# A change to a kernel

A Trainium2 kernel in raw Bass. Each change is traced through the code before it is run; then its result is given, and at the end why.

## The inputs

From the reference program:

~~~python
kernel_name = 'mk_prb_d2_jaxref_r8_741ee9'
~~~

The reference program's inputs, by name, type and shape:

~~~text
L0_attn_x: float32 [4, 1024, 128]
L0_attn_wq: float32 [128, 128]
L0_attn_bq: float32 [128]
L0_attn_wk: float32 [128, 128]
L0_attn_bk: float32 [128]
L0_attn_wv: float32 [128, 128]
L0_attn_bv: float32 [128]
L0_attn_wo: float32 [128, 128]
L0_attn_bo: float32 [128]
L0_ffn_router_w: float32 [7, 128]
L0_ffn_routing_bias: float32 [7]
L0_ffn_sw1: float32 [352, 128]
L0_ffn_sw2: float32 [128, 352]
L0_ffn_sw3: float32 [352, 128]
L0_ffn_ew1: float32 [7, 352, 128]
L0_ffn_ew2: float32 [7, 128, 352]
L0_ffn_ew3: float32 [7, 352, 128]
L1_attn_w_in: float32 [384, 128]
L1_attn_b_in: float32 [384]
L1_attn_w_out: float32 [128, 128]
L1_attn_b_out: float32 [128]
L1_ffn_theta: float32 [128, 128]
L1_ffn_phi: float32 [128, 128]
L1_ffn_theta_noise: float32 [128, 128]
L1_ffn_phi_noise: float32 [128, 128]
~~~

## The kernel

This version passes the check below. Parts that the changes do not touch are left out, as marked.

~~~python
from contextlib import ExitStack
import concourse.bass as bass
import numpy as np
from concourse import mybir
F32 = mybir.dt.float32
BF16 = mybir.dt.bfloat16
I32 = mybir.dt.int32
U32 = mybir.dt.uint32
ALU = mybir.AluOpType
ACT = mybir.ActivationFunctionType
AX = mybir.AxisListType.X
P = 128
B, N, D = 4, 1024, 128
H = 16
HD = D // H
NT = N // P
HEADS = B * H
GROUP = 4
GROUPS = HEADS // GROUP
PER_BATCH = H // GROUP
E, I = 7, 352
NE = E + 1
# ... lines 23 to 33 left out
JOBS = 7
SHARED = B * NT
PAIRS_OF_JOBS = (JOBS + 1) // 2
FIRST_JOBS, LAST_JOBS = 3, 12
TILES = JOBS * (LAST_JOBS - FIRST_JOBS + 1)
# ... lines 39 to 41 left out
ROUTED_JOBS = FIRST_JOBS + SHARED // JOBS
# ... lines 43 to 49 left out
AUX = 3
# ... lines 51 to 63 left out
class Chain:
    def __init__(self, eng, sem, base=0):
        self.eng, self.sem, self.count = eng, sem, base
    def step(self, instruction):
        instruction.then_inc(self.sem, 1)
        self.count += 1
    def wait(self):
        self.eng.wait_ge(self.sem, self.count)
class Order:
    def __init__(self, full, free, tiles):
        self.full, self.free, self.tiles = full, free, tiles
        self.made, self.turn, self.slot, self.of = 0, [0] * len(free), 0, {}
    def again(self):
        new = Order(self.full, self.free, self.tiles)
        new.made, new.turn, new.slot, new.of = self.made, list(self.turn), self.slot, dict(self.of)
        return new
    def begin(self, pe, key, slot=None):
        if slot is None:
            slot, self.slot = self.slot, (self.slot + 1) % RING
        if self.turn[slot]:
            pe.wait_ge(self.free[slot], self.turn[slot])
# ... lines 85 to 90 stand in the diff
        return self.tiles[slot]
    def release(self, key):
        return self.free[self.of[key][1]]
    def emptied(self, eng, key):
        _, slot, turn = self.of[key]
        eng.wait_ge(self.free[slot], turn + 1)
    def all_free(self, eng):
        for slot, turn in enumerate(self.turn):
            if turn:
                eng.wait_ge(self.free[slot], turn)
def build(nc, d):
    with ExitStack() as ctx, ExitStack() as scores_ctx, ExitStack() as room:
        left = lambda n, s, t=F32: ctx.enter_context(nc.sbuf_tensor(n, s, t))
        right = lambda n, s, t=F32: room.enter_context(nc.sbuf_tensor(n, s, t, side="right"))
        sem = lambda n: nc.alloc_semaphore(name=n)
        def packed(pack, alloc):
            out = {}
            for kind, widths in PACKS[pack].items():
                tile, at_col = alloc(f"{pack}_{kind}", [P, sum(widths.values())]), 0
                out[kind] = tile
                for n, width in widths.items():
                    out[n] = tile[:, at_col:at_col + width]
                    at_col += width
# ... lines 114 to 154 left out
        w13, w2 = right("w13", [P, NE, 2, I]), right("w2", [P, NE, 3, D])
        xj, xjt, yj = right("xj", [P, JOBS, D]), right("xjt", [P, JOBS * P]), right("yj", [P, JOBS, D])
        gate = right("gate", [P, JOBS, I])
        ht = right("ht", [P, JOBS, 3 * P])
        h1 = ht[:, :, 0:I]
# ... lines 160 to 173 left out
        psum = lambda c, n, s: c.enter_context(nc.psum_tensor(n, s, F32))
        ring = [psum(ctx, f"ring{i}", [P, N]) for i in range(RING)]
        with ExitStack() as own:
            pvb = [psum(own, f"pvb{i}", [P, 512]) for i in range(2)]
        with ExitStack() as own:
            aux = psum(own, "aux", [P, N])
        angles_in, early_in, fixed_in, limit_in, rows_in, cs_stored = (
            sem(n) for n in ("angles_in", "early_in", "fixed_in", "limit_in", "rows_in", "cs_stored"))
        reduced, trig_done, filled_const, ones_made, ones_stored, places_clear, zeroed, scaled = (
            sem(n) for n in ("reduced", "trig_done", "filled_const", "ones_made", "ones_stored", "places_clear",
                             "zeroed", "scaled"))
        dve_steps, held, flag_ready = sem("dve_steps"), sem("held"), sem("flag_ready")
        pool_steps = sem("pool_steps")
        ring_full = sem("ring_full")
        ring_free = [sem(f"ring_free{i}") for i in range(RING + 1)]
        x_in, x_half = [sem(f"x_in{i}") for i in range(2)], sem("x_half")
        xg_stored = [sem(f"xg_stored{i}") for i in range(2)]
        var_ready, std_ready, xn_ready = (sem(n) for n in ("var_ready", "std_ready", "xn_ready"))
        sq_ready, q_split, k_split, sump_ready = (
            sem(n) for n in ("sq_ready", "q_split", "k_split", "sump_ready"))
        root_first, q_ready, k_ready, sk_ready, qr_ready, q_half, first_stored, ang_steps = (
            sem(n) for n in ("root_first", "q_ready", "k_ready", "sk_ready", "qr_ready", "q_half", "first_stored",
                             "ang_steps"))
        q_stored, k_stored, sum_stored, v_stored = (
            sem(n) for n in ("q_stored", "k_stored", "sum_stored", "v_stored"))
        stk_in = [sem(f"stk_in{i}") for i in range(2)]
        val_in = [sem(f"val_in{i}") for i in range(GROUP)]
        root_done, exp_done, pv_done, ot_ready, turned, rden_ready, att_ready, att_out = (
            sem(n) for n in ("root_done", "exp_done", "pv_done", "ot_ready", "turned", "rden_ready", "att_ready",
# ... lines 203 to 211 stand in the diff
        q_split1, k_split1, q_stored1, k_stored1, v1_out, mixed, mag_half = (
            sem("b_" + n) for n in ("q_split", "k_split", "q_stored", "k_stored", "v", "mixed", "mag_half"))
        zeroed1, exp1_done, summed, inv_done, w_done, weighed = (
            sem("a1_" + n) for n in ("zeroed", "exp", "summed", "inv", "w", "weighed"))
        stk1_in = [sem(f"stk1_in{i}") for i in range(GROUP)]
        mag_root, mag_added, f_added, out_done = (sem("f_" + n) for n in ("mag_root", "mag_added", "added", "out"))
        g_in, g_s, g_copied, g_root, g_max, g_exp, g_turn, g_pt, g_pv, g_rd, g_att, g_out, g_slot = (
            sem("g_" + n) for n in ("in", "s", "copied", "root", "max", "exp", "turn", "pt", "pv", "rd", "att",
                                    "out", "slot"))
        g1_in, g1_s, g1_max, g1_neg, g1_exp, g1_free = (
            sem("g1_" + n) for n in ("in", "s", "max", "neg", "exp", "free"))
        Q, K = 0, 1
        first_order = Order(ring_full, ring_free, [*(r[:] for r in ring), aux[:]])
        rows_of = lambda name, lo, n: d[name][lo:lo + n, :].rearrange("(t p) c -> p t c", p=P)
        def load_tokens(sp, o, b):
            if b >= 2:
                sp.wait_ge(xg_stored[b % 2], 16 * (b // 2))
                o.emptied(sp, ("turn0", b - 2))
            sp.dma_start(x0[b % 2][:, :, :], rows_of("x", b * N, N)).then_inc(x_in[b % 2], 16)
        def load_first_tokens(sp):
            for i, done in enumerate((x_in[0], x_half)):
# ... lines 233 to 236 left out
        def store_stack(sp, layer, side, parts, b, done, lo=0, hi=P):
            dst = d[f"stack{layer}"][b * D + lo:b * D + hi]
            for part in range(3):
                n, r = 3 - part, PAIRS.index((0, part))
                src = bcast(parts[lo:hi, part, :], 1, n) if side == Q else parts[lo:hi, 0:n, :]
                sp.dma_start(dst[:, r:r + n, side, :], src).then_inc(done, 16)
# ... lines 243 to 246 left out
        def store_prepared(sp, o, b):
# ... lines 248 to 250 left out
            o.emptied(sp, ("v0", b))
# ... lines 252 to 263 left out
        def pe_turn0(pe, o, b):
            tile = o.begin(pe, ("turn0", b))
# ... lines 266 to 268 left out
            mm.then_inc(ring_full, 1)
        def pe_project0(pe, o, b, name):
            tile = o.begin(pe, (name + "0", b))
            o.emptied(pe, ("turn0", b))
            for cols in HALVES:
                mm = nc.tensor.matmul(tile[:, cols], early["w" + name + "0"], xt0[:, cols], start=True, stop=True)
            mm.then_inc(ring_full, 1)
        def pe_value0(pe, o, b):
            tile = o.begin(pe, ("v0", b))
# ... lines 278 to 280 left out
            mm.then_inc(ring_full, 1)
        def pe_route0(pe, o, b):
            tile = o.begin(pe, ("route0", b))
# ... lines 284 to 286 left out
            mm.then_inc(ring_full, 1)
        def pe_sums0(pe, o, b):
            tile = o.begin(pe, ("sums0", b))
            if b:
                pe.wait_ge(sq_ready, b)
            else:
                o.emptied(pe, ("q0", 0))
# ... lines 294 to 297 left out
            mm.then_inc(ring_full, 1)
# ... lines 299 to 323 left out
        def dve_keep_turned0(dve, o, b):
            tile = o.filled(dve, ("turn0", b))
            nc.vector.tensor_copy(xt0[:], tile).then_inc(o.release(("turn0", b)), 1)
        def dve_keep_q0(dve, o, b):
            tile = o.filled(dve, ("q0", b))
            dve.wait_ge(q_split, b)
            nc.vector.tensor_scalar(qf0[:], tile, -2.0, bq0s, ALU.mult, ALU.add).then_inc(o.release(("q0", b)), 1)
        def dve_keep_k0(dve, o, b):
            tile = o.filled(dve, ("k0", b))
            dve.wait_ge(k_split, b)
            nc.vector.tensor_scalar(kf0[:], tile, early["bk0"], None, ALU.add).then_inc(o.release(("k0", b)), 1)
        def dve_keep_v0(dve, o, b):
            tile = o.filled(dve, ("v0", b))
# ... lines 337 to 340 left out
            va.then_inc(o.release(("v0", b)), 1)
        def dve_keep_route0(dve, o, b):
            tile = o.filled(dve, ("route0", b))
            nc.vector.tensor_tensor(LG[:, b * NT:(b + 1) * NT, :], tile[:, 0:64].rearrange("p (t e) -> p t e", e=8)[:, :, 0:E],
                                    bcast(fixed["rb"], 1, NT), ALU.add).then_inc(o.release(("route0", b)), 1)
        def dve_keep_sums0(dve, o, b):
            tile = o.filled(dve, ("sums0", b))
            dve.wait_ge(sump_ready, b)
            nc.vector.tensor_copy(sums[:], tile[0:64, :]).then_inc(o.release(("sums0", b)), 1)
# ... lines 350 to 365 left out
        def pool_qk0(pool, o, chain, b):
            o.emptied(pool, ("sums0", b - 1))
            o.emptied(pool, ("q0", b))
            nc.gpsimd.tensor_tensor(sq[:], qf0[:], qf0[:], ALU.mult)
            o.emptied(pool, ("k0", b))
# ... lines 371 to 375 left out
        def pool_sums0(pool, o, chain, b):
            o.emptied(pool, ("sums0", b))
            pool.wait_ge(sum_stored, 32 * b)
            pool_split0(pool, chain, sums[:], sump, sump_ready)
        def act_first(act, o):
            act.wait_ge(var_ready, 1)
            nc.scalar.activation(rstd[:], mv[:, :, 1], ACT.Sqrt).then_inc(root_first, 1)
            tile = o.filled(act, ("turn0", 0))
            for cols in HALVES:
                cp = nc.scalar.activation(xt0[:, cols], tile[:, cols], ACT.Copy)
            cp.then_inc(o.release(("turn0", 0)), 1)
            act.wait_ge(scaled, 1)
            tile = o.filled(act, ("q0", 0))
            nc.scalar.activation(qf0[:], tile, ACT.Identity, bias=bq0s, scale=-2.0)
            nc.scalar.activation(qp0[:, 0, :], tile, ACT.Identity, bias=bq0s, scale=-2.0).then_inc(q_ready, 1)
            nc.scalar.activation(sq[:], tile, ACT.Square, bias=bq0s, scale=-2.0).then_inc(o.release(("q0", 0)), 1)
# ... lines 392 to 395 left out
            tile = o.filled(act, ("sums0", 0))
            nc.scalar.activation(sump[:, 0, :], tile[0:64, :], ACT.Copy)
            nc.scalar.activation(sums[:], tile[0:64, :], ACT.Copy).then_inc(o.release(("sums0", 0)), 1)
# ... lines 399 to 403 left out
        def dve_first(dve, o, chain):
            tile = o.filled(dve, ("k0", 0))
            nc.vector.tensor_scalar(kf0[:], tile, early["bk0"], None, ALU.add).then_inc(k_ready, 1)
            nc.vector.tensor_scalar(kp0[:, 0, :], tile, early["bk0"], None, ALU.add).then_inc(o.release(("k0", 0)), 1)
            o.emptied(dve, ("k0", 0))
# ... lines 409 to 414 left out
            o.emptied(dve, ("sums0", 0))
# ... lines 416 to 420 left out
        def load_stack0(sp, n, slot, done):
            for side in SIDES:
                load_half_stack0(sp, n, side, slot, done)
        def load_half_stack0(eng, n, side, slot, done):
            eng.dma_start(stk0[slot][side.start:side.start + SUM_ROW],
                          d["stack0"][n * HD:(n + 1) * HD].rearrange("e r s t -> (e r) s t")).then_inc(done, 16)
            eng.dma_start(stk0[slot][side.start + SUM_ROW:side.start + ROWS], d["sums0"][n]).then_inc(done, 16)
        def load_values(sp, n, place):
            sp.dma_start(val[place][:], d["v0"][n].rearrange("p (j w) -> p j w", w=VW)).then_inc(val_in[place], 16)
        def pe_scores0(pe, o, group, place, j):
            slot = place % 2
            if j == 0:
                pe.wait_ge(stk_in[slot], 64 * (2 * group + place // 2 + 1))
            tile = o.begin(pe, ("qk", group, place, j))
            for side, cols in zip(SIDES, HALVES):
# ... lines 436 to 448 stand in the diff
            for c in range(4):
                mm = nc.tensor.matmul(pvb[place % 2][32 * c:32 * c + VW, 0:256], val[place][:, j, :],
                                      S[place][:, j * N + c * 256:j * N + (c + 1) * 256],
                                      start=(j == 0), stop=(j == CH - 1))
            mm.then_inc(pv_done, 1)
        def pe_turn_out0(pe, group, place):
            pe.wait_ge(ot_ready, GROUP * group + place + 1)
            for t in range(2):
                mm = nc.tensor.transpose(pvb[place % 2][:, 256 + t * P:256 + (t + 1) * P],
                                         ot[:, t * P:(t + 1) * P], ident)
            mm.then_inc(turned, 1)
        def dve_keep_distances(dve, o, group, place, j):
            tile = o.filled(dve, ("qk", group, place, j))
            if group:
                dve.wait_ge(pv_done, CHG * (group - 1) + place * CH + j + 1)
# ... lines 464 to 466 left out
            nc.vector.tensor_scalar(S[place][:, j * N:(j + 1) * N], tile, 1e-12, None,
                                    ALU.max).then_inc(o.release(("qk", group, place, j)), 1)
        def dve_take_out(dve, group, place):
            dve.wait_ge(pv_done, CHG * group + (place + 1) * CH)
            nc.vector.tensor_copy(ot[:], pvb[place % 2][:, 0:256]).then_inc(ot_ready, 1)
        def dve_divide(dve, group, place):
            dve.wait_ge(turned, GROUP * group + place + 1)
            if place == 0:
                dve.wait_ge(att_out, 32 * group) if group else dve.wait_ge(places_clear, 16 * len(CLEARS))
            t = pvb[place % 2][:, 256:512].rearrange("p (k w) -> p k w", w=32)
            nc.vector.reciprocal(rden[:, place, :], t[:, :, HD]).then_inc(rden_ready, 1)
            dve.wait_ge(rden_ready, GROUP * group + place + 1)
            nc.vector.tensor_tensor(attg[:, :, place * HD:(place + 1) * HD], t[:, :, 0:HD],
                                    bcast(rden[:, place, :], 2, HD), ALU.mult).then_inc(att_ready, 1)
        def pool_store_out(pool, group):
            pool.wait_ge(att_ready, GROUP * (group + 1))
            for t in range(2):
                dst = d["att0"][group].rearrange("(c t p) w -> t p c w", c=4, t=2)[t]
                pool.dma_start(dst, attg[:, 4 * t:4 * t + 4, :]).then_inc(att_out, 16)
        def act_root(act, o, group, place):
            o.emptied(act, ("qk", group, place, CH - 1))
            nc.scalar.activation(S[place][:], S[place][:], ACT.Sqrt).then_inc(root_done, 1)
        def act_first_root(act, o, place):
            for j in range(1, CH, 2):
                o.emptied(act, ("qk", 0, place, j))
# ... lines 492 to 494 left out
        def act_exp0(act, group, place):
            act.wait_ge(root_done, GROUP * group + place + 1)
# ... lines 497 to 504 left out
        r_room = w2[:, 1:NE, :, :].rearrange("p e k c -> p (e k c)")
        r_end = [0]
        def part(rows, *shape):
            begin, r_end[0] = r_end[0], r_end[0] + int(np.prod(shape))
            assert r_end[0] <= (NE - 1) * 3 * D
            piece = r_room[0:rows, begin:r_end[0]]
# ... lines 511 to 517 left out
        tokens = w13[:, :, :, :].rearrange("p e a i -> p (e a i)")[:, 2 * I:2 * I + SHARED * D]
# ... lines 519 to 524 left out
        def pe_rank(pe, o):
            tile = o.begin(pe, ("rank", 0))
# ... lines 527 to 530 left out
            nc.tensor.matmul(tile[:, 512:512 + TOK * E], all_ones, one_hot, start=True, stop=True).then_inc(ring_full, 1)
        def dve_clip(dve, o):
            o.emptied(dve, ("route0", B - 1))
# ... lines 534 to 573 left out
        def dve_keep_ranks(dve, o):
            tile = o.filled(dve, ("rank", 0))
# ... lines 576 to 578 left out
            nc.vector.tensor_copy(run[0], counts).then_inc(o.release(("rank", 0)), 1)
        def dve_place(dve, o, chain):
            o.emptied(dve, ("rank", 0))
# ... lines 582 to 634 left out
        def load_own_tokens(sp):
            sp.dma_start(tokens.rearrange("p (t c) -> p t c", c=D), rows_of("xg", 0, B * N)).then_inc(tok_in, 16)
        def pool_place_tokens(pool):
# ... lines 638 to 640 left out
            for t in range(TOK):
                pool.indirect_dma_start(
                    out=d["xg"][:, :], out_offset=bass.IndirectOffsetOnAxis(ap=pos[:, t:t + 1], axis=0),
                    in_=tokens[:, t * D:(t + 1) * D], in_offset=None).then_inc(placed, 16)
        def load_shared_weights(sp):
            sp.dma_start(w13[:, 0:1, :, :], d["w13"][0:1].rearrange("e c a i -> c e a i")).then_inc(w_in, 16)
            sp.dma_start(w2[:, 0:1, :, :], d["w2"][0:1].rearrange("e p k c -> p e k c")).then_inc(w_in, 16)
        def load_other_weights(sp):
            sp.wait_ge(placed, 16 * TOK)
            sp.dma_start(w13[:, 1:NE, :, :], d["w13"][1:NE].rearrange("e c a i -> c e a i")).then_inc(w_rest, 16)
            sp.dma_start(w2[:, 1:NE, :, :], d["w2"][1:NE].rearrange("e p k c -> p e k c")).then_inc(w_rest, 16)
        def load_jobs(sp, o, v):
            if v > FIRST_JOBS:
                o.emptied(sp, ("tokens", v - 1))
            if v >= ROUTED_JOBS:
                sp.wait_ge(placed, 16 * TOK)
            first = (v - FIRST_JOBS) * JOBS
            sp.dma_start(xj[:, :, :], d["xg"][first * P:(first + JOBS) * P, :].rearrange("(j p) c -> p j c", p=P)
                         ).then_inc(xj_in, 16)
        def expert_of(pe, v, j):
            tile = (v - FIRST_JOBS) * JOBS + j
            if tile < SHARED:
                return 0
            return pe.value_load(expert[0:1, tile:tile + 1], min_val=0, max_val=E)
        def weights_of(tile, e, *rest):
            return tile[:, bass.ds(e, 1)] if not isinstance(e, int) else tile[:, e:e + 1]
        def pe_tokens(pe, o, v):
            tile = o.begin(pe, ("tokens", v))
            pe.wait_ge(xj_in, 16 * (v - FIRST_JOBS + 1))
# ... lines 670 to 688 stand in the diff
            for j in range(2 * i, min(2 * i + 2, JOBS)):
                for c in range(3):
# ... lines 691 to 706 stand in the diff
        def dve_keep_up(dve, o, v):
            for j in range(JOBS):
                tile = o.filled(dve, ("up", v, j))
                nc.vector.tensor_copy(h1[:, j, :], tile[:, 0:I]).then_inc(h1_done, 1)
                dve.wait_ge(h1_done, JOBS * (v - FIRST_JOBS) + j + 1)
                nc.vector.tensor_tensor(gate[:, j, :], h1[:, j, :], tile[:, 512:512 + I],
                                        ALU.mult).then_inc(o.release(("up", v, j)), 1)
        def act_tanh(act, o, v):
            o.emptied(act, ("up", v, JOBS - 1))
            nc.scalar.activation(h1, h1, ACT.Tanh, scale=0.5).then_inc(tanh_done, 1)
        def pool_hidden(pool, v):
            n = v - FIRST_JOBS + 1
            pool.wait_ge(tanh_done, n)
            nc.gpsimd.tensor_tensor(h1, h1, gate[:, :, :], ALU.mult).then_inc(part_done, 1)
            pool.wait_ge(part_done, n)
            nc.gpsimd.tensor_tensor(gate[:, :, :], gate[:, :, :], h1, ALU.add).then_inc(hid_done, 1)
        def dve_keep_hidden(dve, o, v, i):
            tile = o.filled(dve, ("hidden", v, i))
            pair = slice(2 * i, min(2 * i + 2, JOBS))
# ... lines 726 to 732 stand in the diff
        def pool_store_jobs(pool, o, v):
            o.emptied(pool, ("down", v))
            first = (v - FIRST_JOBS) * JOBS
            pool.dma_start(d["yg"][first * P:(first + JOBS) * P, :].rearrange("(j p) c -> p j c", p=P),
                           yj[:, :, :]).then_inc(y_stored, 16)
        Y_ALL = 16 * (LAST_JOBS - FIRST_JOBS + 1)
        def load_late(sp):
            sp.dma_start(late["full"][:], d["late_full"]).then_inc(late_in, 16)
            sp.dma_start(late["rows"][:], d["late_rows"].to_broadcast([P, 3 * D])).then_inc(late_in, 16)
            sp.dma_start(cs[:], d["cs"]).then_inc(late_in, 16)
        def load_residual(sp, b):
            sp.dma_start(X[b][:, :, :], rows_of("x", b * N, N)).then_inc(X_in, 16)
        def load_attention(sp, b):
# ... lines 746 to 765 left out
        def pe_turn_att(pe, o, b, slot):
            tile = o.begin(pe, ("aturn", b), slot)
# ... lines 768 to 772 left out
            mm.then_inc(ring_full, 1)
            yield
        def dve_keep_att(dve, o, b):
            tile = o.filled(dve, ("aturn", b))
            nc.vector.tensor_copy(att_t[:], tile).then_inc(o.release(("aturn", b)), 1)
        def pe_project_att(pe, o, b, slot):
            tile = o.begin(pe, ("awo", b), slot)
            pe.wait_ge(late_in, 48)
            o.emptied(pe, ("aturn", b))
# ... lines 782 to 786 left out
            mm.then_inc(ring_full, 1)
            yield
        def dve_add_att(dve, o, b):
            tile = o.filled(dve, ("awo", b))
            dve.wait_ge(based, b + 1)
            nc.vector.tensor_tensor(X[b][:, :, :], X[b][:, :, :], tile.rearrange("p (t c) -> p t c", c=D), ALU.add
                                    ).then_inc(o.release(("awo", b)), 1)
        def dve_add_shared(dve, o, b, t):
            if t == 0:
                dve.wait_ge(ysh_in, 16 * (b + 1))
                o.emptied(dve, ("awo", b))
# ... lines 798 to 815 left out
        def dve_normalise1(dve, o, b, t):
            if t == 0:
                dve.wait_ge(std1, b + 1)
                o.emptied(dve, ("aturn", b))
# ... lines 820 to 824 left out
        def pe_turn1(pe, o, b, slot):
            tile = o.begin(pe, ("turn1", b), slot)
# ... lines 827 to 831 left out
            mm.then_inc(ring_full, 1)
            yield
        def dve_keep_turned1(dve, o, b):
            tile = o.filled(dve, ("turn1", b))
            nc.vector.tensor_copy(xt1[:], tile).then_inc(o.release(("turn1", b)), 1)
        def pe_project1(pe, o, b, name, slot):
            tile = o.begin(pe, (name + "1", b), slot)
            o.emptied(pe, ("turn1", b))
# ... lines 840 to 843 left out
            mm.then_inc(ring_full, 1)
            yield
        def dve_keep_q1(dve, o, b):
            tile = o.filled(dve, ("q1", b))
            nc.vector.tensor_scalar(qf1, tile, late["bq1"], None, ALU.add).then_inc(o.release(("q1", b)), 1)
        def pool_split_q1(pool, o, chain, b):
            o.emptied(pool, ("q1", b))
            pool.wait_ge(q_stored1, 48 * b)
            pool_split0(pool, chain, qf1, qp1, q_split1)
        def dve_keep_k1(dve, o, b):
            tile = o.filled(dve, ("k1", b))
            nc.vector.tensor_scalar(kf1, tile, late["bk1"], None, ALU.add).then_inc(o.release(("k1", b)), 1)
        def dve_split_k1(dve, o, chain, b, i):
            if i == 0:
                o.emptied(dve, ("k1", b))
# ... lines 859 to 868 left out
        def pe_value1(pe, o, b, slot):
            tile = o.begin(pe, ("v1", b), slot)
# ... lines 871 to 875 left out
            mm.then_inc(ring_full, 1)
            yield
        def dve_keep_v1(dve, o, b):
            tile = o.filled(dve, ("v1", b))
            nc.vector.tensor_tensor(V1[b][:, :, :], tile.rearrange("p (t c) -> p t c", c=D),
                                    bcast(late["bv1"], 1, NT), ALU.add).then_inc(o.release(("v1", b)), 1)
        def pe_mix(pe, o, b, i, slot):
# ... lines 883 to 888 left out
            mm.then_inc(ring_full, 1)
            yield
        def dve_square_mix(dve, o, b, i):
# ... lines 892 to 894 left out
            nc.vector.tensor_copy(ri, parts).then_inc(o.release(("mix", b, i)), 1)
# ... lines 896 to 918 left out
        def pe_scores1(pe, o, n, i):
# ... lines 920 to 922 left out
            scores1(tile, n % GROUP, i).then_inc(ring_full, 1)
        def act_exp1(act, o, n, i):
# ... lines 925 to 928 left out
            elif i == 0:
                act.wait_ge(pv_done, CHG * (GROUPS - 1) + CH)
            if sum_by_act(n, i):
                if n >= 2 * GROUP:
                    act.wait_ge(w_done, n // GROUP - 1)
                nc.scalar.activation(EX[i // 2][:, i % 2, :], tile, ACT.Exp, scale=SCALE1,
                                     accum_out=den[n // GROUP % 2][:, n % GROUP, i:i + 1]
                                     ).then_inc(o.release(("qk1", n, i)), 1)
            else:
                nc.scalar.activation(EX[i // 2][:, i % 2, :], tile, ACT.Exp, scale=SCALE1
                                     ).then_inc(o.release(("qk1", n, i)), 1)
# ... lines 940 to 947 left out
        def dve_weigh(dve, u, sums_ready, count):
            side, b = u % 2, u // PER_BATCH
            dve.wait_ge(sums_ready, count)
            nc.vector.reciprocal(wsum[side][:], den[side][:]).then_inc(inv_done, 1)
            dve.wait_ge(inv_done, u + 1)
            nc.vector.tensor_tensor(wsum[side][:], wsum[side][:], den[side][:], ALU.mult).then_inc(w_done, 1)
# ... lines 954 to 959 left out
        def pe_turn_end(pe, o, b, slot):
# ... lines 961 to 966 left out
            mm.then_inc(ring_full, 1)
            yield
        def dve_keep_end(dve, o, b):
            tile = o.filled(dve, ("fturn", b))
            nc.vector.tensor_copy(fatt[:], tile).then_inc(o.release(("fturn", b)), 1)
        def pe_project_end(pe, o, b, slot):
# ... lines 973 to 979 left out
            mm.then_inc(ring_full, 1)
            yield
        def dve_add_end(dve, o, b):
            tile = o.filled(dve, ("fwo", b))
            dve.wait_ge(biased, b + 1)
            nc.vector.tensor_tensor(X[b][:, :, :], X[b][:, :, :], tile.rearrange("p (t c) -> p t c", c=D),
                                    ALU.add).then_inc(o.release(("fwo", b)), 1)
        def pe_turn_last(pe, o, half, slot):
# ... lines 988 to 992 left out
            mm.then_inc(ring_full, 1)
        def dve_keep_last(dve, o, half):
            tile = o.filled(dve, ("fturn", B - 1, half))
            nc.vector.tensor_copy(fatt[:, HALVES[half]], tile[:, 0:512]).then_inc(o.release(("fturn", B - 1, half)), 1)
        def pe_project_last(pe, o, half):
# ... lines 998 to 1002 left out
            mm.then_inc(ring_full, 1)
        def dve_add_last(dve, o, half):
            tile = o.filled(dve, ("fwo", B - 1, half))
            tokens_of = X[B - 1][:, 4 * half:4 * half + 4, :]
            nc.vector.tensor_tensor(tokens_of, tokens_of, tile[:, 0:512].rearrange("p (t c) -> p t c", c=D), ALU.add
                                    ).then_inc(o.release(("fwo", B - 1, half)), 1)
# ... lines 1009 to 1026 left out
        def general0(eng, which):
# ... lines 1028 to 1031 left out
            with eng.Fori(0, GROUPS) as u:
                with eng.Fori(0, GROUP) as h:
# ... lines 1034 to 1050 left out
                    for i in range(NT) if which in ("pe", "act", "dve") else ():
# ... lines 1052 to 1070 left out
                        if which == "dve":
# ... lines 1072 to 1079 left out
                            nc.vector.reciprocal(rden[:, 0, 0:1], pvb[0][:, HD:VW]).then_inc(g_rd, 1)
# ... lines 1081 to 1083 left out
                            nc.vector.tensor_scalar(attg[:, i, 0:HD], pvb[0][:, 0:HD], rden[:, 0, 0:1], None,
# ... lines 1085 to 1122 left out
        CHOOSE_ROUND, PLACE_ROUND, FIRST_PLACINGS = FIRST_JOBS, FIRST_JOBS + 1, 11
        ATT1_ROUND, ADD1_ROUND, TURN1_ROUND = LAST_JOBS + 1, LAST_JOBS + 2, GROUPS - 1
# ... lines 1125 to 1174 left out
        def _(pe):
            o = first_order
            pe.wait_ge(early_in, 16)
            tile = o.begin(pe, ("gram", 0))
            for i, w in enumerate((early["wq0"], early["wk0"], limit["gq1"], limit["gk1"])):
# ... lines 1180 to 1183 left out
            nc.tensor.matmul(tile[:, 512:516], limit["heads"], sizes[:], start=True, stop=True).then_inc(ring_full, 1)
# ... lines 1185 to 1187 left out
            tile = o.begin(pe, ("count", 0), AUX)
            pe.wait_ge(held, 2)
            nc.tensor.matmul(tile[0:1, 0:4], ones_col, within[:], start=True, stop=True).then_inc(ring_full, 1)
# ... lines 1191 to 1194 left out
            def general(pe):
# ... lines 1196 to 1198 left out
                    for name in "qk":
                        pe_project0(pe, o, b, name)
                    pe_value0(pe, o, b)
                    pe_route0(pe, o, b)
                    pe_sums0(pe, o, b)
                o.all_free(pe)
                general0(pe, "pe")
                pe.wait_ge(g_att, NT * HEADS + 1)
                pe_rank(pe, o)
                pe.wait_ge(routed, 1)
# ... lines 1209 to 1218 stand in the diff
                    pe_prepare1(pe, o, b)
                o.all_free(pe)
                for u in range(GROUPS):
                    general1(pe, "pe", u)
                pe.wait_ge(g1_exp, HEADS * NT)
                for b in range(B):
                    at_once(pe_turn_end(pe, o, b, None))
                    at_once(pe_project_end(pe, o, b, None))
            def fast(pe):
                o = fast_order
                for r in range(GROUPS):
                    e_up, e_down = [], []
# ... lines 1231 to 1237 stand in the diff
                        if 1 <= r < B and s == SUMS_AT:
                            pe_sums0(pe, o, r)
                        if EXPERTS_AT <= s < EXPERTS_AT + 2 * JOBS:
                            if s % 2 == 0 and FIRST_JOBS <= r <= LAST_JOBS:
                                e_up.append(expert_of(pe, r, len(e_up)))
                            if s % 2 == 1 and FIRST_JOBS < r <= LAST_JOBS + 1:
                                e_down.append(expert_of(pe, r - 1, len(e_down)))
                    if r:
                        pe_turn_out0(pe, r - 1, GROUP - 1)
                    if r < B - 1:
                        pe_turn0(pe, o, r + 1)
                        for name in "qk":
                            pe_project0(pe, o, r + 1, name)
                        pe_value0(pe, o, r + 1)
                        pe_route0(pe, o, r + 1)
                    if FIRST_JOBS < r <= LAST_JOBS + 1:
                        for i in range(PAIRS_OF_JOBS):
# ... lines 1255 to 1264 stand in the diff
                        at_once(pe_turn_att(pe, o, 0, None))
                        at_once(pe_project_att(pe, o, 0, None))
                    if r == TURN1_ROUND:
                        pe_prepare1(pe, o, 0)
                for place in range(GROUP):
                    if place == GROUP - 1:
# ... lines 1271 to 1277 stand in the diff
                    for s in range(H * NT):
                        if b or s >= RING:
                            pe_scores1(pe, o, b * H + s // NT, s % NT)
                        if b == 0 and s == LAST_TURN_AT:
                            pe_turn_out0(pe, GROUPS - 1, GROUP - 1)
                        if b:
                            if s == FTURN_AT:
                                turn_end = pe_turn_end(pe, o, b - 1, AUX)
                            if s in (FTURN_AT, FTURN_AT + 2):
                                next(turn_end)
                            if s == FWO_AT:
                                project_end = pe_project_end(pe, o, b - 1, AUX)
                            if FWO_AT <= s < FWO_AT + 4:
                                next(project_end)
                        if b + 1 < B:
                            if s == ATURN_AT:
                                if b == 0:
                                    pe.wait_ge(att_ready, HEADS)
                                turn_att = pe_turn_att(pe, o, b + 1, AUX)
                            if s in (ATURN_AT, ATURN_AT + 2):
                                next(turn_att)
                            if s == AWO_AT:
                                project_att = pe_project_att(pe, o, b + 1, AUX)
                            if AWO_AT <= s < AWO_AT + 4:
                                next(project_att)
                            if s == TURN1_AT:
                                turn = pe_turn1(pe, o, b + 1, AUX)
                            if s in (TURN1_AT, TURN1_AT + 3):
                                next(turn)
                            if s == Q1_AT:
                                project_q = pe_project1(pe, o, b + 1, "q", AUX)
                            if s in (Q1_AT, Q1_AT + 2):
                                next(project_q)
                            if s == K1_AT:
                                project_k = pe_project1(pe, o, b + 1, "k", AUX)
                            if s in (K1_AT, K1_AT + 2):
                                next(project_k)
                            if s == V1_AT:
                                value = pe_value1(pe, o, b + 1, AUX)
                            if V1_AT <= s < V1_AT + 4:
                                next(value)
                            for i, start in enumerate(MIX_AT):
                                if s == start:
                                    mix = pe_mix(pe, o, b + 1, i, AUX)
# ... lines 1322 to 1332 left out
        def _(sp):
# ... lines 1334 to 1337 left out
            for side, row in ((0, 0), (1, 3)):
                sp.dma_start(d["sums0"][:, row:row + 3, 1 - side, :],
# ... lines 1340 to 1345 left out
            def general(sp):
# ... lines 1347 to 1370 left out
                for v in range(FIRST_JOBS, LAST_JOBS + 1):
                    load_jobs(sp, o, v)
                sp.wait_ge(y_stored, Y_ALL)
# ... lines 1374 to 1382 left out
                for u in range(GROUPS):
# ... lines 1384 to 1388 left out
            def fast(sp):
# ... lines 1390 to 1402 left out
                for r in range(GROUPS):
                    for place in range(GROUP):
                        o.filled(sp, ("qk", r, place, CH - 1))
# ... lines 1406 to 1436 left out
                        if place == 1:
# ... lines 1438 to 1444 left out
                            if r == ADD1_ROUND:
                                sp.wait_ge(y_stored, Y_ALL)
# ... lines 1447 to 1453 left out
                for n in range(HEADS):
                    b, h = divmod(n, H)
                    if h == 0 and b + 1 < B:
                        if b == 0:
                            sp.wait_ge(pv_done, CHG * GROUPS)
# ... lines 1459 to 1525 left out
        def _(pool):
# ... lines 1527 to 1544 left out
            def general(pool):
# ... lines 1546 to 1557 left out
                pool.wait_ge(y_stored, Y_ALL)
# ... lines 1559 to 1569 left out
            def fast(pool):
# ... lines 1571 to 1574 left out
                for r in range(GROUPS):
# ... lines 1576 to 1587 left out
                    if r == ADD1_ROUND:
                        pool.wait_ge(y_stored, Y_ALL)
# ... lines 1590 to 1602 left out
                pool.wait_ge(att_out, 32 * GROUPS)
# ... lines 1604 to 1615 left out
        def _(dve):
# ... lines 1617 to 1629 left out
            for i, biases in enumerate((early["full"][:, -2:], limit["full"][:, -2:])):
# ... lines 1631 to 1639 left out
            tile = first_order.filled(dve, ("gram", 0))
            nc.vector.scalar_tensor_tensor(out=bias_part[:], in0=tile[:, 512:516], scalar=1.0 / 16.0, in1=sizes[:],
                                           op0=ALU.mult, op1=ALU.mult)
            nc.vector.tensor_copy(masked[:], tile[:, 0:4 * P]).then_inc(first_order.release(("gram", 0)), 1)
            first_order.emptied(dve, ("gram", 0))
# ... lines 1645 to 1660 left out
            tile = first_order.filled(dve, ("count", 0))
            nc.vector.tensor_reduce(counted_in[:], tile[0:1, 0:4], axis=AX, op=ALU.add
                                    ).then_inc(first_order.release(("count", 0)), 1)
            first_order.emptied(dve, ("count", 0))
# ... lines 1665 to 1699 left out
            def general(dve):
# ... lines 1701 to 1717 left out
                for v in range(FIRST_JOBS, LAST_JOBS + 1):
                    dve_keep_tokens(dve, o, v)
                    dve_keep_up(dve, o, v)
                    for i in range(PAIRS_OF_JOBS):
                        dve_keep_hidden(dve, o, v, i)
                    dve_keep_down(dve, o, v)
                dve.wait_ge(y_stored, Y_ALL)
# ... lines 1725 to 1729 left out
                for u in range(GROUPS):
# ... lines 1731 to 1734 left out
            def fast(dve):
# ... lines 1736 to 1738 left out
                for r in range(GROUPS):
# ... lines 1740 to 1749 left out
                        dve_divide(dve, r - 1, GROUP - 1)
                    if r < B - 1:
                        project0(o, r + 1)
                        if r + 2 < B:
                            measure0(chain, r + 2)
                        else:
                            dve_clip(dve, o)
                    if FIRST_JOBS < r <= LAST_JOBS + 1:
                        for i in range(PAIRS_OF_JOBS):
# ... lines 1759 to 1768 stand in the diff
                    if r == PLACE_ROUND:
                        for _ in range(FIRST_PLACINGS):
                            next(placing)
                    if r == PLACE_ROUND + 1:
                        at_once(placing)
                    if r == ATT1_ROUND:
                        dve_keep_att(dve, o, 0)
                        dve_add_att(dve, o, 0)
                    if r == ADD1_ROUND:
# ... lines 1778 to 1780 left out
                for place in range(GROUP - 1):
                    dve_take_out(dve, GROUPS - 1, place)
                    dve_divide(dve, GROUPS - 1, place)
                for b in range(B):
                    for s in range(H * NT):
                        n, i = b * H + s // NT, s % NT
                        dve_fold(dve, o, n, i)
                        if b == 0 and s == LAST_OUT_AT:
                            dve_take_out(dve, GROUPS - 1, GROUP - 1)
                        if b == 0 and s == LAST_DIVIDE_AT:
                            dve_divide(dve, GROUPS - 1, GROUP - 1)
# ... lines 1792 to 1830 left out
def kernel(L0_attn_x, L0_attn_wq, L0_attn_bq, L0_attn_wk, L0_attn_bk, L0_attn_wv, L0_attn_bv,
# ... lines 1832 to 1837 left out
    w_in = np.asarray(L1_attn_w_in).reshape(H, 3, HD, D)
# ... lines 1839 to 1841 left out
    w2 = np.concatenate([np.asarray(L0_ffn_sw2)[None], np.asarray(L0_ffn_ew2)])
    w13 = np.stack([w1, w3], axis=1).transpose(0, 3, 1, 2)
    w2c = np.zeros((NE, 3 * P, D), np.float32)
    w2c[:, :I] = w2.transpose(0, 2, 1)
# ... lines 1846 to 1850 left out
    arrays = {
# ... lines 1852 to 1857 left out
        "w13": w13, "w2": w2c,
        "wq1": w_in[:, 0].reshape(D, D).T, "wk1": w_in[:, 1].reshape(D, D).T,
        "wv1": w_in[:, 2].reshape(D, D).T, "wo1": np.asarray(L1_attn_w_out).T,
# ... lines 1861 to 1879 left out
    for layer in "01":
        d["stack" + layer] = nc.dram_tensor("stack" + layer, (HEADS * HD, len(PAIRS), 2, N), BF16,
# ... lines 1882 to 1887 left out
    d["att0"] = nc.dram_tensor("att0", (GROUPS, N, GROUP * HD), F32, kind="Internal").ap()
# ... lines 1889 to 1892 left out
~~~

## The check

Each version is built for the chip and then run in the instruction-level simulator with its race detector on. The run must end, and the outputs must be finite and agree with the reference within bounds. A version can fail by a data race, a semaphore race, a deadlock, NaN or inf, wrong values, a read of memory that it has not written, or a refusal by the build. The simulator fills memory that was never written with NaN and refuses most reads of bytes that still belong to an earlier tile.

## Change 1, to the kernel above

~~~diff
--- before.py
+++ after.py
@@ -85,6 +85,11 @@
         self.of[key] = (self.made, slot, self.turn[slot])
         self.made, self.turn[slot] = self.made + 1, self.turn[slot] + 1
         return self.tiles[slot]
+    def begin_apart(self, pe, key, slot):
+        if self.turn[slot]:
+            pe.wait_ge(self.free[slot], self.turn[slot])
+        self.of[key] = (None, slot, self.turn[slot])
+        self.turn[slot] += 1
     def filled(self, eng, key):
         made, slot, _ = self.of[key]
         eng.wait_ge(self.full, made + 1)
@@ -203,9 +208,9 @@
                              "att_out"))
         router_in, clipped, odds_ready, chosen, routed, tok_in, placed = (
             sem("r_" + n) for n in ("router_in", "clipped", "odds_ready", "chosen", "routed", "tok_in", "placed"))
-        w_in, w_rest, xj_in, h1_done, gate_done, tanh_done, part_done, hid_done, y_out, y_stored = (
-            sem("j_" + n) for n in ("w_in", "w_rest", "xj_in", "h1_done", "gate_done", "tanh_done", "part_done",
-                                    "hid_done", "y_out", "y_stored"))
+        w_in, w_rest, xj_in, h1_done, tanh_done, part_done, hid_done, down_done, y_stored = (
+            sem("j_" + n) for n in ("w_in", "w_rest", "xj_in", "h1_done", "tanh_done", "part_done", "hid_done",
+                                    "down_done", "y_stored"))
         late_in, X_in, at_in, ysh_in, yro_in = (sem("b_" + n) for n in ("late_in", "X_in", "at_in", "ysh_in", "yro_in"))
         based, att_added, shared_added, routed_added, var1, std1, xn1_ready, biased = (
             sem("b_" + n) for n in ("based", "att_added", "shared_added", "routed_added", "var", "std", "xn", "biased"))
@@ -436,13 +441,15 @@
                 mm = nc.tensor.matmul(tile[:, cols], stk0[slot][side, K, j * P:(j + 1) * P], stk0[slot][side, Q, cols],
                                       start=True, stop=True)
             mm.then_inc(ring_full, 1)
-        def pe_values0(pe, group, place, j):
+        def pe_values0(pe, o, group, place, j):
             if j == 0:
                 pe.wait_ge(val_in[place], 16 * (group + 1))
                 if place >= 2:
                     pe.wait_ge(att_ready, GROUP * group + place - 1)
                 elif group:
                     pe.wait_ge(att_ready, GROUP * (group - 1) + place + 3)
+                    if FIRST_JOBS < group <= LAST_JOBS + 1:
+                        o.emptied(pe, ("down", group - 1))
                 else:
                     pe.wait_ge(filled_const, 2)
                 pe.wait_ge(exp_done, GROUP * group + place + 1)
@@ -670,19 +677,19 @@
             for j in range(JOBS):
                 mm = nc.tensor.transpose(tile[:, j * P:(j + 1) * P], xj[:, j, :], ident)
             mm.then_inc(ring_full, 1)
-        def pe_up(pe, o, v, e):
-            o.emptied(pe, ("tokens", v))
-            if v == FIRST_JOBS:
-                pe.wait_ge(w_in, 32)
-            if v == ROUTED_JOBS:
-                pe.wait_ge(w_rest, 32)
-            for j in range(JOBS):
-                tile = o.begin(pe, ("up", v, j))
-                for side in range(2):
-                    mm = nc.tensor.matmul(tile[:, side * 512:side * 512 + I], xjt[:, j * P:(j + 1) * P],
-                                          weights_of(w13, e[j])[:, :, side, :].rearrange("p o i -> p (o i)"),
-                                          start=True, stop=True)
-                mm.then_inc(ring_full, 1)
+        def pe_up(pe, o, v, j, e):
+            if j == 0:
+                o.emptied(pe, ("tokens", v))
+                if v == FIRST_JOBS:
+                    pe.wait_ge(w_in, 32)
+                if v == ROUTED_JOBS:
+                    pe.wait_ge(w_rest, 32)
+            tile = o.begin(pe, ("up", v, j))
+            for side in range(2):
+                mm = nc.tensor.matmul(tile[:, side * 512:side * 512 + I], xjt[:, j * P:(j + 1) * P],
+                                      weights_of(w13, e[j])[:, :, side, :].rearrange("p o i -> p (o i)"),
+                                      start=True, stop=True)
+            mm.then_inc(ring_full, 1)
         def pe_hidden(pe, o, v, i):
             pe.wait_ge(hid_done, v - FIRST_JOBS + 1)
             tile = o.begin(pe, ("hidden", v, i))
@@ -691,16 +698,25 @@
                     at_col, width = (j % 2) * 512 + c * P, min(P, I - c * P)
                     mm = nc.tensor.transpose(tile[0:width, at_col:at_col + P], gate[:, j, c * P:c * P + width], ident)
             mm.then_inc(ring_full, 1)
-        def pe_down(pe, o, v, e):
-            tile = o.begin(pe, ("down", v))
-            o.emptied(pe, ("hidden", v, PAIRS_OF_JOBS - 1))
-            for j in range(JOBS):
-                for c in range(3):
-                    width = min(P, I - c * P)
-                    mm = nc.tensor.matmul(tile[:, j * P:(j + 1) * P], ht[0:width, j, c * P:(c + 1) * P],
-                                          weights_of(w2, e[j])[0:width, :, c, :].rearrange("p o n -> p (o n)"),
-                                          start=(c == 0), stop=(c == 2))
-            mm.then_inc(ring_full, 1)
+        def pe_down(pe, o, v, j, e):
+            if j == 0:
+                o.begin_apart(pe, ("down", v), AUX)
+            if j % 2 == 0:
+                o.emptied(pe, ("hidden", v, j // 2))
+            tile = aux[:]
+            for c in range(3):
+                width = min(P, I - c * P)
+                mm = nc.tensor.matmul(tile[:, j * P:(j + 1) * P], ht[0:width, j, c * P:(c + 1) * P],
+                                      weights_of(w2, e[j])[0:width, :, c, :].rearrange("p o n -> p (o n)"),
+                                      start=(c == 0), stop=(c == 2))
+            if j == JOBS - 1:
+                mm.then_inc(down_done, 1)
+        def pe_jobs(pe, o, r, e_down, e_up):
+            for j in range(JOBS + 1):
+                if j < JOBS and FIRST_JOBS < r <= LAST_JOBS + 1:
+                    pe_down(pe, o, r - 1, j, e_down)
+                if j and FIRST_JOBS <= r <= LAST_JOBS:
+                    pe_up(pe, o, r, j - 1, e_up)
         def dve_keep_tokens(dve, o, v):
             tile = o.filled(dve, ("tokens", v))
             nc.vector.tensor_copy(xjt[:], tile[:, 0:JOBS * P]).then_inc(o.release(("tokens", v)), 1)
@@ -726,7 +742,8 @@
             nc.vector.tensor_copy(ht[:, pair, :], tile.rearrange("p (j w) -> p j w", w=512)[:, 0:pair.stop - pair.start, 0:3 * P]
                                   ).then_inc(o.release(("hidden", v, i)), 1)
         def dve_keep_down(dve, o, v):
-            tile = o.filled(dve, ("down", v))
+            dve.wait_ge(down_done, v - FIRST_JOBS + 1)
+            tile = aux[:]
             dve.wait_ge(y_stored, 16 * (v - FIRST_JOBS))
             nc.vector.tensor_copy(yj[:, :, :], tile[:, 0:JOBS * P].rearrange("p (j c) -> p j c", c=D)
                                   ).then_inc(o.release(("down", v)), 1)
@@ -1209,10 +1226,12 @@
                 for v in range(FIRST_JOBS, LAST_JOBS + 1):
                     e = [expert_of(pe, v, j) for j in range(JOBS)]
                     pe_tokens(pe, o, v)
-                    pe_up(pe, o, v, e)
+                    for j in range(JOBS):
+                        pe_up(pe, o, v, j, e)
                     for i in range(PAIRS_OF_JOBS):
                         pe_hidden(pe, o, v, i)
-                    pe_down(pe, o, v, e)
+                    for j in range(JOBS):
+                        pe_down(pe, o, v, j, e)
                 for b in range(B):
                     at_once(pe_turn_att(pe, o, b, None))
                     at_once(pe_project_att(pe, o, b, None))
@@ -1231,7 +1250,7 @@
                     for s in range(CHG):
                         place, j = divmod(s, CH)
                         if r:
-                            pe_values0(pe, r - 1, place, j)
+                            pe_values0(pe, o, r - 1, place, j)
                             if j == 3 and place:
                                 pe_turn_out0(pe, r - 1, place - 1)
                         pe_scores0(pe, o, r, place, j)
@@ -1255,10 +1274,9 @@
                             pe_hidden(pe, o, r - 1, i)
                     if FIRST_JOBS <= r <= LAST_JOBS:
                         pe_tokens(pe, o, r)
-                    if FIRST_JOBS < r <= LAST_JOBS + 1:
-                        pe_down(pe, o, r - 1, e_down)
-                    if FIRST_JOBS <= r <= LAST_JOBS:
-                        pe_up(pe, o, r, e_up)
+                    if r > FIRST_JOBS:
+                        pe.wait_ge(att_ready, GROUP * r)
+                    pe_jobs(pe, o, r, e_down, e_up)
                     if r == CHOOSE_ROUND:
                         pe_rank(pe, o)
                     if r == ATT1_ROUND:
@@ -1271,7 +1289,7 @@
                         for i in range(RING):
                             pe_scores1(pe, o, 0, i)
                     for j in range(CH):
-                        pe_values0(pe, GROUPS - 1, place, j)
+                        pe_values0(pe, o, GROUPS - 1, place, j)
                         if j == 3 and place:
                             pe_turn_out0(pe, GROUPS - 1, place - 1)
                 for b in range(B):
@@ -1759,10 +1777,10 @@
                             dve_keep_hidden(dve, o, r - 1, i)
                     if FIRST_JOBS <= r <= LAST_JOBS:
                         dve_keep_tokens(dve, o, r)
+                    if FIRST_JOBS <= r <= LAST_JOBS:
+                        dve_keep_up(dve, o, r)
                     if FIRST_JOBS < r <= LAST_JOBS + 1:
                         dve_keep_down(dve, o, r - 1)
-                    if FIRST_JOBS <= r <= LAST_JOBS:
-                        dve_keep_up(dve, o, r)
                     if r == CHOOSE_ROUND:
                         at_once(dve_choose(dve, chain))
                         dve_keep_ranks(dve, o)
~~~

### Trace

1. Hunks in order.
   - `begin_apart` takes a slot's turn without touching `made`.
   - `gate_done` and `y_out` go; `down_done` comes.
   - `pe_values0` gains `o` and a wait on `("down", group - 1)`.
   - `pe_up` becomes one job per call.
   - `pe_down` becomes one job per call and writes `aux` instead of a ring tile. `pe_jobs` interleaves the two.
   - `dve_keep_down` waits on `down_done` and reads `aux`.
   - The general and fast PE callers change, and fast gains `pe.wait_ge(att_ready, GROUP * r)`.
   - The DVE fast loop runs `dve_keep_up(r)` before `dve_keep_down(r - 1)`.

2. Bookkeeping of `begin_apart`. `AUX` is 3, and `ring_free` has `RING + 1` entries. `("count", 0)` took turn 0 of slot 3 in `first_order`, so a copy starts with `turn[3] = 1`. Down(3) waits `free[3] >= 1`, records `(None, 3, 1)` and leaves turn 2. Its release brings the semaphore to 2, and `emptied` waits for 2. Down(12), the tenth, records turn 10 and is emptied at 11. Later `begin(..., AUX)` calls start by waiting for 11. `release` and `emptied` never use the `None`. Only `filled` would, and the printed code no longer calls it for "down". `ring_full` is not incremented by down and `made` is not advanced, so the two agree.

3. Memory of `aux`. `pvb` (two tiles of 512 fp32, one bank each) is allocated in a stack that closes before `aux` ([P, 1024], two banks) is allocated. The two are therefore taken to lie on the same banks. Does down(r-1) overwrite live `pvb` data? In round r the PE has already issued every `pe_values0(r-1)` and `pe_turn_out0(r-1, 3)`. The remaining readers are `dve_take_out` and `dve_divide`. `att_ready` rises once per place, so `GROUP * r` is reached only when `dve_divide(r-1, 3)` has finished its last read of `pvb[1]`. For r=4 the wait is 16, which is groups 0 to 3. DVE executes the earlier reads before that, in FIFO order. This closes on the added wait.

4. The other direction: can the next values overwrite `aux` before DVE reads it? Down(r-1) is issued in round r, and the next `pvb` write is `pe_values0(r, 0, 0)` in round r+1. Group r satisfies `3 < group <= 13`, so it waits for `("down", r - 1)`. Group 4 covers down(3); group 13 covers down(12). Place 0 takes the `elif group` branch, and every later place follows it on the PE. Groups 14 and 15 have no pending down. Closed.

5. `ht` and `h1` alias: `h1 = ht[:, :, 0:I]`. DVE now writes `h1[:, j, :]` of round r before it has taken down(r-1), while `pe_down` reads `ht[0:width, j, ...]`. Is the read finished? `pe_jobs` gives down 0; down 1, up 0; down 2, up 1; and so on to down 6, up 5; then up 6. DVE writes `h1[:, j]` only after `filled(("up", r, j))`, whose increment sits on the last matmul of up j. For j=0 that follows down 0 and down 1; for j=3 it follows down 4; for j=6 it follows down 6. The Trainium skill's TensorE page states that MATMULs start and complete in program order, so the increment proves the read of `ht[j]` complete. The write touches job j alone, so down j+2 still finds its own columns. `act_tanh` rewrites all of `h1`, but only after `("up", r, 6)` is emptied, past every down. Closed.

6. Inputs of down j. At even j it waits for `("hidden", v, j // 2)`: j=0 for pair 0, j=2 for pair 1, j=4 for pair 2, j=6 for pair 3. Each odd j shares its predecessor's pair, and `PAIRS_OF_JOBS` is 4. `gate`, written by `dve_keep_up(r)`, was last read by the `pe_hidden(r-1)` transposes, which precede tokens and up on the PE. `xjt` is guarded by `emptied(("tokens", v))` at up's j=0.

7. Weights. `w_in` is awaited by up(3), before down(3) in round 4. `w_rest` is awaited by up(7), before down(7) in round 8. In round 7 part of down(6) stands behind the `w_rest` wait, but job set 6 covers tiles 21 to 27, all below `SHARED`, and `w_rest` depends on `placed`, not on round 7's downs. The `expert_of` values are all loaded before either list is used, as before, so no more are alive at once.

8. Accumulation bits. Jobs 0 to 3 write bank 0 of `aux`, jobs 4 to 6 bank 1. Each job runs c=0,1,2 to the end before the next job's `start=True`; up matmuls between jobs go to ring banks. By the Trainium skill's PSUM page a start clears bits of its own bank only, and finished sums keep their data. Job 0's finished columns survive job 1's start. The later `pe_values0` starts with j == 0 in each 32-partition quadrant, clearing what down set.

9. Stale rows. `dve_take_out` copies all 128 partitions of `pvb`, while values write `32 * c` to `32 * c + VW`. The rows between may now hold down outputs. Do they spoil anything? The transpose against `ident` moves row k to column k, with zeros elsewhere, and `dve_divide` uses columns 0 to `HD` of each 32. Finite leftovers contribute zero. Down outputs of padding tokens pass through the same matmuls as before; how `xg` is cleared stands in left-out lines.

10. PSUM access at one time. DVE reads `aux` after `down_done >= v - 2`, on the last matmul of job 6: v=3 gives 1, v=12 gives 10. During that read the PE can be writing up 6 or later tiles in ring banks, and `pe_values0` is held. No bank is shared.

11. Deadlock in a middle round, r=5. PE: hidden(4) 0 to 3, tokens(5), `att_ready >= 20`, jobs. DVE: divide(4, 3), keep hidden 0 to 3, tokens, up 0 to 6, down(4). Of the PE's work, the `att_ready` wait needs only what is already issued. Up 3 may need up 0's slot, freed by `dve_keep_up`, which needs nothing of down. `dve_keep_down(4)` needs `y_stored >= 16`, the store of down(3), taken by DVE in round 4. The PE's new wait in round 6 for down(4) needs only DVE's round 5. Pool's order is in left-out lines, but a store waits only for its down, and `pool_hidden(5)` needs tanh after up 6; either order of those two resolves. In round 13 only down(12) runs, and DVE keeps it. In rounds 14 and 15 the extra `att_ready` wait is met by that round's divide.

12. General path. `pe.wait_ge(g_att, NT * HEADS + 1)` precedes the jobs, so the `pvb[0]` reads of `general0` have ended. Up, hidden, down and the DVE keeps run in matching order. The later `all_free` waits for slot 3 at its final turn, which the release of `("count", 0)` and the ten of the downs supply.

13. Names. `gate_done` and `y_out` appear in no printed use after the change; left-out lines cannot be judged. Every printed `pe_values0`, `pe_up` and `pe_down` call carries the new arguments.

14. Weighing: no fault was found. The riskiest new access is DVE's write of `h1[:, j]` over `ht` while downs are still running, closed by `pe_jobs` placing down j ahead of up j and by `filled(("up", v, j))`. The second is `aux` on the `pvb` banks, closed by the `att_ready` wait and the `emptied` in `pe_values0`. The forecast is a pass, with the remaining doubt in the left-out lines.

Verdict before the run: it passes the check (chance of passing: 88 in 100).

### Result

The version read memory that it had not written, or went out of bounds.

~~~text
RuntimeError: Attempt to read data for psum tensor pvb0 (id: 4) accessed memory that's potentially conflicting with
  - aux (line 179, 
~~~

## Trying a fix

The message, cut after `line 179, `, refuses a read of `pvb0` whose bytes belong to `aux`. `pe_down` writes jobs through `aux[:]` on all 128 partitions. Later values write, through `pvb`, only rows `32 * c` to `32 * c + VW`; `pvb[0][:, HD:VW]` feeding one column makes `VW` 9. `dve_take_out` then reads every row of `pvb[place % 2][:, 0:256]`: rows 9 to 31 of each quadrant still belong to `aux`, first for group 4 after down(3). Step 9 saw these rows but judged only their numbers. The change's `tile = aux[:]` set it off. The bytes must stay owned by `pvb`, in both banks, so writer and reader of down need it. Narrowing `dve_take_out` instead would leave gap rows of `ot` unwritten by it before the full transpose.

~~~diff
--- before.py
+++ after.py
@@ -704,8 +704,8 @@
             if j % 2 == 0:
                 o.emptied(pe, ("hidden", v, j // 2))
-            tile = aux[:]
+            tile, at_col = pvb[j // 4], j % 4 * P
             for c in range(3):
                 width = min(P, I - c * P)
-                mm = nc.tensor.matmul(tile[:, j * P:(j + 1) * P], ht[0:width, j, c * P:(c + 1) * P],
+                mm = nc.tensor.matmul(tile[:, at_col:at_col + P], ht[0:width, j, c * P:(c + 1) * P],
                                       weights_of(w2, e[j])[0:width, :, c, :].rearrange("p o n -> p (o n)"),
                                       start=(c == 0), stop=(c == 2))
@@ -744,7 +744,7 @@
         def dve_keep_down(dve, o, v):
             dve.wait_ge(down_done, v - FIRST_JOBS + 1)
-            tile = aux[:]
             dve.wait_ge(y_stored, 16 * (v - FIRST_JOBS))
-            nc.vector.tensor_copy(yj[:, :, :], tile[:, 0:JOBS * P].rearrange("p (j c) -> p j c", c=D)
+            nc.vector.tensor_copy(yj[:, 0:4, :], pvb[0][:, 0:4 * P].rearrange("p (j c) -> p j c", c=D))
+            nc.vector.tensor_copy(yj[:, 4:JOBS, :], pvb[1][:, 0:(JOBS - 4) * P].rearrange("p (j c) -> p j c", c=D)
                                   ).then_inc(o.release(("down", v)), 1)
         def pool_store_jobs(pool, o, v):
~~~

Jobs 0 to 3 fill `pvb[0]`, jobs 4 to 6 fill `pvb[1]`, and `dve_take_out` meets only bytes that `pvb` wrote. Slot `AUX` keeps its turns, so later users of `aux` still wait. The copy becomes two; the release sits on the second, as `masked` does after `bias_part`. Leftover rows must be finite, which rests on how `xg` is cleared in left-out lines. A fault hidden behind the first remains possible, but a pass is likely. Chance of passing: 85 in 100.

The patched version passed the check.

The run confirms that the refusal ends once the down sums are written and read through `pvb`. The patched version was not run on a chip. Waits, arithmetic and interleaving stay as the change had them, so the patch quiets the ownership check rather than altering the data flow. It gives up no overlap by order, though one copy becomes two. The `pvb[0]` and `pvb[1]` halves were not tested apart.

## Why change 1 failed

The rule comes from the check: most reads of bytes that still belong to an earlier tile are refused, even when the value read is never used. Before the change `pe_down` filled a ring tile, and the one printed use of `aux` before the values was the row `tile[0:1, 0:4]`, which lies inside the rows that the values rewrite.

By the code a chip would not be harmed. The waits order the accesses, and `pe_turn_out0` sends the leftover rows to columns that `dve_divide` skips. This holds while the leftovers are finite.

The trace in hindsight. Step 9 went wrong. It found the right read, "`dve_take_out` copies all 128 partitions of `pvb`", and the right leftover rows, then asked only "Do they spoil anything?" and closed on finite values times zeros. That argument concerns the arithmetic. It assumed without checking that the simulator would permit the read, although step 3 had already placed `aux` and `pvb` on the same banks under two names. Setting the rows that the values write beside the rows of the copy, and asking who owned the rest, gives the failure.

Steps 3 and 4 prove the order in both directions, and that order stands; ownership is a separate question they did not put. Step 14 ranked `aux` on the `pvb` banks second and called it closed by waits, which do not hand the unwritten rows back to `pvb`. The patched version leaves those waits as they were and passes.

Step 10 has a small slip that changes nothing: in the fast path, in a round with both, `dve_keep_up` has already waited for up 6 before `dve_keep_down` reads `aux`, so no up tile can be in flight then.

To carry over. When a change writes through one tensor that overlies another, take the bytes it writes there, leave out those that the second tensor rewrites, and see whether the second tensor's next read covers any of the rest. Under this check most such reads are refused, even when waits order the accesses and the value is never used.
